# Linear-attention transformer layer followed by a top-two mixture-of-experts feed-forward

A Trainium2 kernel in raw Bass, and a series of changes to it. Each change is traced through the code, then its result is given.

The kernel walks eight batches of 512 tokens, and within a batch eight head pairs, one `step(b, p)` each. The tensor engine projects queries, keys and values, forms scores and states and, inside the same steps, runs the output projection two steps behind and the previous batch's feed-forward and gate. ScalarE evacuates PSUM, takes exponentials and GELUs and makes most high parts of the split operands; VectorE makes most low parts, the feature maps and the layer norms; GpSimd does sums, weight splits and scatters. Afterwards 39 tiles of routed rows pass through the experts and are summed per unit. The eight PSUM banks are reused for many purposes, and all order between engines and DMA queues comes from counted semaphores.

## The inputs

The reference program's inputs, by name, type and shape:

~~~text
L0_attn_x: float32 [8, 512, 128]
L0_attn_ln1_g: float32 [128]
L0_attn_ln1_b: float32 [128]
L0_attn_Wq: float32 [128, 1024]
L0_attn_Wk: float32 [128, 1024]
L0_attn_Wv: float32 [128, 1024]
L0_attn_Wo: float32 [1024, 128]
L0_attn_ln2_g: float32 [128]
L0_attn_ln2_b: float32 [128]
L0_attn_Wf1: float32 [128, 512]
L0_attn_Wf2: float32 [512, 128]
L0_ffn_gate_w: float32 [128, 8]
L0_ffn_gate_b: float32 [8]
L0_ffn_w1: float32 [8, 128, 512]
L0_ffn_b1: float32 [8, 512]
L0_ffn_w2: float32 [8, 512, 128]
L0_ffn_b2: float32 [8, 128]
~~~

## The kernel

This version passes the check below. Parts that the changes do not touch are left out, as marked.

~~~python
from contextlib import ExitStack
import concourse.bass as bass
from concourse import mybir
F32 = mybir.dt.float32
F32R = mybir.dt.float32r
BF16 = mybir.dt.bfloat16
U32 = mybir.dt.uint32
I32 = mybir.dt.int32
ALU = mybir.AluOpType
ACT = mybir.ActivationFunctionType
AX = mybir.AxisListType
P = 128
B, T, D = 8, 512, 128
CH = T // P
H, DH = 16, 64
PAIRS = H // 2
DV1 = DH + 1
NF = 4
F = NF * P
E = 8
TOKENS = B * T
EPS_LN = 1e-5
EPS_DEN = 1e-6
WIDE = 2 * P
REGION = TOKENS + WIDE
PAIR_ROWS = 2 * TOKENS
ROW = 132
TILES = 39
RING = 8
YRING = 6
EARLY = 17
DUMMY = TILES - PAIR_ROWS // WIDE
PAD_DEST = PAIR_ROWS
DUMMY_DEST = PAD_DEST + E * WIDE
WORK = 19
RESULTS = DUMMY_DEST + E * WIDE
TWO_ROWS = 2 * T * (B - 2)
SETTLED = TWO_ROWS // WIDE + E - 1
UNITS = [(b, 0, CH) for b in range(B - 2)] + [(b, c, CH // 2) for b in (B - 2, B - 1) for c in (0, CH // 2)]
TURN = list(range(10))
BY_PE = list(range(2, 10))
READ = 8
def build(nc, x_d, ln1_g, ln1_b, wq_d, wk_d, wv_d, wo_d, ln2_g, ln2_b, wf1_d, wf2_d,
          gate_w, gate_b, w1_d, b1_d, w2_d, b2_d, out_d):
    rows_d = nc.dram_tensor("routed_rows", (E * REGION + DUMMY * WIDE, ROW), F32, kind="Internal").ap()
    res_d = nc.dram_tensor("expert_results", (RESULTS, D), F32, kind="Internal").ap()
    x3_d = nc.dram_tensor("moe_input", (TOKENS, D), F32, kind="Internal").ap()
    with ExitStack() as ctx:
        def sb(name, shape, dt=F32):
            return ctx.enter_context(nc.sbuf_tensor(name, shape, dt))
        def sem(name):
            return ctx.enter_context(nc.semaphore(name))
# ... lines 53 to 77 left out
        PARTS = [(0, 0, P), (1, 0, P), (2, 0, 512), (0, P, 1024), (1, P, 1024), (2, 512, 1024)]
# ... lines 79 to 92 left out
        def chunks(ap):
            return ap.rearrange("p (c d) -> p c d", c=CH)
# ... lines 95 to 120 left out
        MS = TOKENS // WIDE
        gt32 = take(E * MS).rearrange("p (e m) -> p e m", e=E)
        REST = TILES - EARLY
# ... lines 124 to 185 left out
        def ps(name, n):
            return ctx.enter_context(nc.psum_tensor(name, [P, n * 512], F32))
        bkA, bkB, bkC = (ps(n, 1)[:, :] for n in ("bank_q", "bank_k", "bank_u"))
        sc_banks = ps("banks_sc", 2)[:, :]
        o_banks = ps("banks_o", 2)[:, :]
        bkY = ps("bank_y", 1)[:, :]
        bkE, bkF = sc_banks[:, 0:512], sc_banks[:, 512:1024]
        bkG, bkH = o_banks[:, 0:512], o_banks[:, 512:1024]
        bank = [bkA, bkB, bkC, bkE, bkF, bkG, bkH, bkY]
        ld_stage = [sem(f"ld_stage{n}") for n in range(2)]
        ld_wq, ld_wk, ld_wv, ld_wo, ld_cols, ld_gate, ld_w2_b1, ld_b2 = (
            sem(n) for n in ("ld_wq", "ld_wk", "ld_wv", "ld_wo", "ld_cols", "ld_gate", "ld_w2_b1", "ld_b2"))
        wof_hi, wof_lo = sem("wof_hi"), sem("wof_lo")
        ld_xln, ld_xres = sem("ld_xln"), sem("ld_xres")
        cst, cst_dve, whi, wlo, w1hi, w1lo = (sem(n) for n in ("cst", "cst_dve", "whi", "wlo", "w1hi", "w1lo"))
        q_mm, k_mm, v_mm, sc_mm, kt_mm, u_mm, o_mm, ot_mm, wo_mm = (
            sem(n) for n in ("q_mm", "k_mm", "v_mm", "sc_mm", "kt_mm", "u_mm", "o_mm", "ot_mm", "wo_mm"))
        q_relu, q_exp, k_relu, k_exp, v_sb, kt_sb, ot_hi, yT_sb = (
            sem(n) for n in ("q_relu", "q_exp", "k_relu", "k_exp", "v_sb", "kt_sb", "ot_hi", "yT_sb"))
        q_phi, k_phi, a_msk, s_part, s_sb, o_den, o_sb, ot_lo = (
            sem(n) for n in ("q_phi", "k_phi", "a_msk", "s_part", "s_sb", "o_den", "o_sb", "ot_lo"))
        ln_st, ln_mv, ln_ve, ln_r, ln_x = ([sem(f"{a}{n}") for n in range(3)]
# ... lines 208 to 226 left out
        LOW, HIGH = slice(0, DH), slice(DH, P)
        def by_chunk(rows):
            return rows.rearrange("(c p) d -> p c d", p=P)
        CST_ALL = 17
        PLAN_ROWS = 13
        PLAN_EARLY = PLAN_ROWS + 4
        PLAN_CLASSES = PLAN_EARLY + 5
        PLAN_PADS = PLAN_CLASSES + 2
        PLAN_DONE = PLAN_PADS + 16
        HALF = NF // 2
        TP_STEPS = 4
        RK_STEPS = 5
        def applied(u):
            return sum(UNITS[v][2] for v in TURN[:TURN.index(u) + 1])
        def unit_rows(u):
            ub, c, n = UNITS[u]
            return xc[:, ub, c:c + n, :]
        def unit_pairs(u, k):
            ub, c, n = UNITS[u]
            return z[ub][:, c:c + n, k, :]
        def unit_bank(u):
            bk = (bkB, bkY, bkF, bkC, bkE, bkA, bkH, bkG)[BY_PE.index(u)]
            n = UNITS[u][2]
            return bk[:, 0:n * P].rearrange("p (c d) -> p c d", c=n)
        def apart(eng):
            eng.wait_ge(nh_set, 1)
        block = ctx.enter_context(nc.Block())
        @block.sync
        def _(sp):
            def load_x(tile, b, done):
                sp.dma_start(tile, by_chunk(x_d[b])).then_inc(done, 16)
            load_x(xln, 0, ld_xln)
            sp.dma_start(w_in[0], wq_d).then_inc(ld_wq, 16)
            sp.dma_start(w_in[1], wk_d).then_inc(ld_wk, 16)
            sp.dma_start(stage[:, 0, :], wf1_d).then_inc(ld_stage[0], 16)
            sp.dma_start(stage[:, 1, :].rearrange("p (t n) -> p t n", t=NF),
                         wf2_d.rearrange("(t p) n -> p t n", p=P)).then_inc(ld_stage[1], 16)
            def load_xln(b):
                sp.wait_ge(f1_mm, b)
                load_x(xln, b, ld_xln)
            def sequence(b):
                if b > 0:
                    sp.wait_ge(xx_sb, b)
                    load_x(xres, b, ld_xres)
                if b + 2 < B:
                    load_xln(b + 2)
                if b + 2 < E:
# ... lines 274 to 277 left out
            def store_x3(b):
                sp.wait_ge(ln_x[2], b + 1)
                sp.dma_start(by_chunk(x3_d[b * T:(b + 1) * T, :]), routed[:, :, 0, 0:D]).then_inc(x3_st, 16)
            load_xln(1)
            load_x(xres, 0, ld_xres)
            sp.wait_ge(wof_lo, 3)
            for e in range(2):
                sp.dma_start(stage[:, e, :], w1_d[e]).then_inc(ld_stage[e], 16)
            sp.wait_ge(wlo, len(PARTS))
            sp.dma_start(w2[:, :].rearrange("p (e t n) -> p e t n", e=E, t=NF),
                         w2_d.rearrange("e (t p) n -> p e t n", p=P)).then_inc(ld_w2_b1, 16)
            sp.dma_start(b1_cols[:, :].rearrange("p (e f) -> p e f", e=E),
                         b1_d.rearrange("e (f p) -> p e f", p=P), allow_slow_non_contiguous=True).then_inc(ld_w2_b1, 16)
            for b in range(B):
                sequence(b)
# ... lines 293 to 299 left out
            sp.wait_ge(w1lo, E)
            sp.dma_start(b2_rows, b2_d.rearrange("e f -> (e f)").partition_broadcast(P)).then_inc(ld_b2, 16)
            sp.wait_ge(plan, PLAN_ROWS)
            sp.wait_ge(sct, 16 * 2 * CH * (B - 2))
            sp.wait_ge(k_phi, PAIRS * B)
            for t in range(EARLY - 1):
                load_tile(t)
# ... lines 307 to 320 left out
            def load_unit(u):
                b, c, n = UNITS[u]
                at = 2 * (b * T + c * P)
                sp.dma_start(z[b][:, c:c + n, :, :], res_d[at:at + 2 * n * P, :].rearrange(
                    "(c p k) d -> p c k d", p=P, k=2)).then_inc(ld_z[u], 16)
            def store_unit(u):
                b, c, n = UNITS[u]
                sp.wait_ge(c_out, applied(u))
                sp.dma_start(out_d[b, c * P:(c + n) * P, :].rearrange("(c p) d -> p c d", p=P),
                             unit_rows(u)).then_inc(out_st, 16)
# ... lines 331 to 340 left out
        def _(pe):
            def split3(out, w, wcols, m, mcols, first=True, last=True):
                pe.matmul(out, w[0][:, wcols], m[0][:, mcols], start=first, stop=False)
                pe.matmul(out, w[1][:, wcols], m[0][:, mcols], start=False, stop=False)
                return pe.matmul(out, w[0][:, wcols], m[1][:, mcols], start=False, stop=last)
            def blk(c, n=P):
                return slice(c * n, (c + 1) * n)
            ALLT = slice(0, T)
            def turn(out, src):
                for c in range(CH):
                    mm = pe.transpose(out[:, blk(c)], src(c), ident[:, :])
                return mm
            def q_proj(par, p):
                split3(bkA[:, :], wq, blk(p), hT[par], ALLT).then_inc(q_mm, 1)
            def k_proj(par, p):
                split3(bkB[:, :], wk, blk(p), hT[par], ALLT).then_inc(k_mm, 1)
            def v_proj(par, half, c, bk=bkE):
                h, out = hT[par], bk[:, :]
                pe.matmul(out, h[0][:, blk(c)], wv[0][:, blk(half, 512)], start=True, stop=False)
                pe.matmul(out, h[1][:, blk(c)], wv[0][:, blk(half, 512)], start=False, stop=False)
                pe.matmul(out, h[0][:, blk(c)], wv[1][:, blk(half, 512)], start=False, stop=True).then_inc(v_mm, 1)
            def front_t(b):
                pe.wait_ge(ln_x[0], b + 1)
                for c in range(CH):
                    if c % 2 == 0:
                        mm = pe.transpose(bkB[:, blk(c)], xln[:, c, :], ident)
                    else:
                        mm = pe.matmul(bkB[:, blk(c)], xln[:, c, :], exchange, start=True, stop=True)
                mm.then_inc(f1_mm, 1)
            def otr(g):
                pe.wait_ge(o_sb, g + 1)
                turn(bkF, lambda c: on[:, c, :]).then_inc(ot_mm, 1)
            def wo_acc(g):
                p = g % PAIRS
                pe.wait_ge(ot_lo, g + 1)
                if p == 0 and g > 0:
                    pe.wait_ge(yT_sb, g // PAIRS)
                split3(bkY[:, :], wo, blk(p), oT, ALLT, first=(p == 0), last=(p == PAIRS - 1)).then_inc(wo_mm, 1)
            def y_t(b, out):
                pe.wait_ge(yT_sb, b + 1)
                turn(out, lambda c: colT[:, blk(c)]).then_inc(yt_mm, 1)
            def h2_t(b, out):
                pe.wait_ge(ln_x[1], b + 1)
                turn(out, lambda c: x1[:, c, :]).then_inc(h2_mm, 1)
            def ffn1(b, f, out):
                if f == 0:
                    pe.wait_ge(h2_lo, b + 1)
                split3(out[:, :], wf1, blk(f), h2T, ALLT).then_inc(ff1_mm, 1)
            def ffn2(b, out):
                for f in range(NF):
                    pe.wait_ge(g_lo, b * NF + f + 1)
                    g = [gT[0][:, f, :], gT[1][:, f, :]]
                    mm = split3(out[:, :], wf2, blk(f), g, ALLT, first=(f == 0), last=(f == NF - 1))
                mm.then_inc(ff2_mm, 1)
            def y2_t(b, out):
                pe.wait_ge(y2_sb, b + 1)
                turn(out, lambda c: colT[:, blk(c)]).then_inc(y2_mm, 1)
            def x3_t(b, out):
                pe.wait_ge(ln_x[2], b + 1)
                turn(out, lambda c: routed[:, c, 0, 0:D]).then_inc(x3_mm, 1)
            def gate(b, out):
                pe.wait_ge(x3T_sb, b + 1)
                for c in range(CH):
                    mm = pe.matmul(out[:, blk(c, E)], colT[:, blk(c)], gw[:, :], start=True, stop=True)
                mm.then_inc(gate_mm, 1)
            def ranks(b, out):
                pe.wait_ge(tp, (b + 1) * TP_STEPS)
                flat = chosen[:, :, :].rearrange("p c e -> p (c e)")
                pe.matmul(out[:, 0:CH * E], before[:, :], flat, start=True, stop=False)
                for c in range(1, CH):
                    pe.matmul(out[:, c * E:CH * E], ones_b[:, :], flat[:, 0:(CH - c) * E], start=False,
                              stop=(c == CH - 1))
                for c in range(CH):
                    mm = pe.matmul(out[:, CH * E:(CH + 1) * E], ones_b[:, :], chosen[:, c, :], start=(c == 0),
                                   stop=(c == CH - 1))
                mm.then_inc(rank_mm, 1)
            HEADS = [slice(h * DH, (h + 1) * DH) for h in range(2)]
            def columns(g):
                b, p = g // PAIRS, g % PAIRS
                pe.wait_ge(kt_sb, g + 1)
                pe.wait_ge(v_sb, 2 * CH * b + (CH if p < PAIRS // 2 else 2 * CH))
                for c in range(CH - 1):
                    for h, hs in enumerate(HEADS):
                        mm = pe.matmul(bkC[hs, blk(c, DV1)], ktok[:, c, hs],
                                       va[:, c, 2 * p + h, :], start=True, stop=True)
                mm.then_inc(u_mm, 1)
                pe.wait_ge(a_msk, g + 1)
                for c in range(CH):
                    for h in range(2):
                        for rows in HEADS:
                            pe.matmul((bkG, bkH)[h][rows, blk(c, DV1)], am[h][:, c, rows],
                                      va[:, c, 2 * p + h, :], start=(c == 0), stop=False)
            def across(g):
                cur = g % 2
                pe.wait_ge(s_sb, g + 1)
                for c in range(1, CH):
                    if c == 2 and g + 1 < B * PAIRS:
                        pe.wait_ge(v_sb, min(CH + g + 1, 2 * CH * B))
                    for n, rows in enumerate(HEADS):
                        for h, hs in enumerate(HEADS):
                            mm = pe.matmul((bkG, bkH)[h][rows, blk(c, DV1)], qT[cur][hs, blk(2 * c + n, DH)],
                                           state[hs, c - 1, :], start=False, stop=(c == CH - 1))
                mm.then_inc(o_mm, 1)
            def scores(g):
                def part(c, n, queries):
                    at = slice(c * P + queries.start, c * P + queries.stop)
                    for h, hs in enumerate(HEADS):
                        mm = pe.matmul((bkE, bkF)[h][HEADS[n], at], kT[g % 2][hs, blk(2 * c + n, DH)],
                                       qT[g % 2][hs, at], start=True, stop=True)
                    return mm
                for c in range(0, CH, 2):
                    part(c, 0, slice(0, P))
                    part(c + 1, 1, slice(0, P))
                    part(c, 1, HIGH)
                    mm = part(c + 1, 0, LOW)
                mm.then_inc(sc_mm, 1)
            def keys_t(g):
                for c in range(CH - 1):
                    mm = pe.transpose(bkC[:, blk(c)], kT[g % 2][:, blk(c)], ident[:, :])
                mm.then_inc(kt_mm, 1)
            def a_free(g):
                pe.wait_ge(q_phi, min(g + 2, B * PAIRS))
            def b_free(g):
                pe.wait_ge(k_phi, min(g + 2, B * PAIRS))
            def step(b, p):
                g = b * PAIRS + p
                first, last = b == 0, b == B - 1
                nxt = g + 1 < B * PAIRS
                npar, np_ = (g + 1) // PAIRS % 2, (g + 1) % PAIRS
                if g > 0:
                    columns(g - 1)
                    if p == 2 and not first:
                        a_free(g - 1)
                        y_t(b - 1, bkA)
                    if p == 3 and not last:
                        b_free(g - 1)
                        front_t(b + 1)
                    across(g - 1)
                if g == 0:
                    pe.wait_ge(k_phi, 1)
                if g > 1:
                    pe.wait_ge(ot_lo, g - 1)
                if p == 4 and not first:
                    pe.wait_ge(gelu_sb, b * NF)
                scores(g)
                if p != 3:
                    keys_t(g)
                if not first:
                    if p == 3:
                        h2_t(b - 1, bkC)
                    if p == 5:
                        y2_t(b - 1, bkB)
                    if p == 6:
                        x3_t(b - 1, bkB)
                if p == 1 and g > 1:
                    wo_acc(g - 2)
                if nxt:
                    a_read = {2: [(x1_sb, b)], 5: [(y2_sb, b)], 7: [(lg_sb, b)]}.get(p, [])
                    if p == 0 and b > 1:
                        a_read = [(cnt_sb, b)]
                    for what, count in a_read:
                        if not first:
                            pe.wait_ge(what, count)
                    if g == 0:
                        pe.wait_ge(wlo, 5)
                    q_proj(npar, np_)
                if p in (5, 6):
                    wo_acc(g - 2)
                if nxt:
                    if p == 3 and not last:
                        pe.wait_ge(h32_sb, b + 2)
                    b_read = {5: [(s3_sb, b)], 6: [(x3T_sb, b)]}.get(p, [])
                    for what, count in b_read:
                        if not first:
                            pe.wait_ge(what, count)
                    k_proj(npar, np_)
                if g == 2:
                    pe.wait_ge(wof_lo, 1)
                if g > 1 and p not in (1, 5, 6):
                    wo_acc(g - 2)
                if p == 3:
                    if not first:
                        pe.wait_ge(h232_sb, b)
                    keys_t(g)
                pe.wait_ge(a_msk, g + 1)
                if g == 0:
                    pe.wait_ge(wlo, 6)
                if p < CH:
                    v_proj(b % 2, 1, p)
# ... lines 530 to 534 left out
                if not first:
                    if p == 3:
# ... lines 537 to 539 left out
                        ffn1(b - 1, 1, bkB)
                        pe.wait_ge(v_sb, CH + g + 1)
                        ffn1(b - 1, 2, bkE)
                        pe.wait_ge(ot_lo, g)
                        ffn1(b - 1, 3, bkF)
                    if p == 4:
                        a_free(g)
                        ffn2(b - 1, bkA)
                    if p == 6:
                        a_free(g)
                        gate(b - 1, bkA)
                    if p == 7 and not last:
                        a_free(g)
                        ranks(b - 1, bkA)
            pe.wait_ge(cst, 3)
            front_t(0)
            pe.wait_ge(cst, CST_ALL)
            pe.wait_ge(h_lo, 1)
            pe.wait_ge(wlo, 1)
            q_proj(0, 0)
            pe.wait_ge(wlo, 2)
            k_proj(0, 0)
            pe.wait_ge(wlo, 3)
            for c in range(CH):
                v_proj(0, 0, c, (bkC, bkE, bkF, bkG)[c])
            pe.wait_ge(v_sb, CH)
            for b in range(B):
                for p in range(PAIRS):
                    step(b, p)
            X, L, Y, R, S = bank[0], bank[2:4], bank[5:7], bank[1], bank[7]
            def expert(t):
                return pe.value_load(tile_e[0:1, t:t + 1], min_val=0, max_val=E - 1)
            def rows_t(t):
                n = t % RING
                if t >= 1:
                    pe.wait_ge(xt_lo, t)
                pe.wait_ge(ld_xg[n], 16 * (t // RING + 1))
                for k in range(2):
                    mm = pe.transpose(X[:, blk(k)], xg[n][:, k, 0:D], ident[:, :])
                mm.then_inc(xt_mm, 1)
            def layer1(t):
                pe.wait_ge(w1_now_hi, t + 1)
# ... lines 582 to 584 left out
                for f in range(NF):
                    if t >= 1 and f % HALF == 0:
                        pe.wait_ge((ht_a, ht_v)[f // HALF], t)
                    out = L[f // 2][:, blk(f % 2, WIDE)]
                    split3(out, w1_now[t % 2], blk(f), a, slice(0, WIDE)).then_inc(l1_mm, 1)
            def layer2(t):
                if t >= 2:
# ... lines 592 to 594 left out
                for k in range(2):
                    for f in range(NF):
                        mm = pe.matmul(Y[t % 2][:, blk(k)], hTe[t % 2][:, f, blk(k)],
                                       w2[:, bass.ds(e[t] * F + f * D, D)], start=(f == 0), stop=(f == NF - 1))
                mm.then_inc(l2_mm, 1)
                if t + 1 == EARLY:
                    pe.wait_ge(plan, PLAN_DONE)
                if t + 1 < TILES:
                    e[t + 1] = expert(t + 1)
            def unit_sum(u):
# ... lines 605 to 607 left out
                pe.matmul(out, ident[:, :], unit_pairs(u, 1), start=False, stop=False)
                pe.matmul(out, ident[:, :], unit_rows(u), start=False, stop=True).then_inc(c_mm, 1)
            b = B - 1
            def ffn1_three():
                for f, bk in enumerate((bkF, R, S)):
                    ffn1(b, f, bk)
            def ffn1_last():
                pe.wait_ge(gelu_sb, b * NF + 1)
                ffn1(b, NF - 1, bkF)
            def x3_tail():
                pe.wait_ge(y2_sb, B)
                x3_t(b, R)
            def gate_tail():
                pe.wait_ge(s3_sb, B)
                gate(b, S)
# ... lines 623 to 683 left out
            pe.wait_ge(yb_sb, TILES)
            for u in BY_PE[-2:]:
                unit_sum(u)
        @block.scalar
        def _(act):
            def copy(out, src):
                return act.activation(out, src, ACT.Copy)
            def y_copy(b):
                act.wait_ge(wo_mm, PAIRS * (b + 1))
                to, at = (a.rearrange("p (c m j) -> p c m j", m=2, j=P) for a in (colT, bkY[:, :]))
                copy(to[:, :, 0, :], at[:, :, 0, :])
                copy(to[:, :, 1, 0:DH], at[:, :, 1, DH:P])
                copy(to[:, :, 1, DH:P], at[:, :, 1, 0:DH]).then_inc(yT_sb, 1)
            def front_scale(b, reuse):
                act.wait_ge(f1_mm, b + 1)
                if reuse:
                    act.wait_ge(h_lo, b)
                act.activation(h32, bkB[:, :], ACT.Identity, bias=cols[:, 1:2], scale=cols[:, 0:1]).then_inc(h32_sb, 1)
            def front_high(b, par):
                act.wait_ge(h32_sb, b + 1)
                copy(hT[par][0][:, :], h32).then_inc(h_hi, 1)
            def scale2(b, src):
                act.wait_ge(h2_mm, b + 1)
                act.activation(h232, src[:, :], ACT.Identity, bias=cols[:, 3:4], scale=cols[:, 2:3]).then_inc(h232_sb, 1)
            def h2_copy(b):
                act.wait_ge(h232_sb, b + 1)
                copy(h2T[0][:, :], h232).then_inc(h2_hi, 1)
            def gelus(b, fs, banks):
                for f in fs:
                    act.wait_ge(ff1_mm, b * NF + f + 1)
                    act.activation(g32[f], banks[f][:, :], ACT.Gelu).then_inc(gelu_sb, 1)
            def exp_table():
                act.activation(probe[:, 1:2], probe[:, 0:1], ACT.Exp)
            def y2_copy(b, src):
                act.wait_ge(ff2_mm, b + 1)
                copy(colT, src[:, :]).then_inc(y2_sb, 1)
            def x3_copy(b, src):
                act.wait_ge(x3_mm, b + 1)
                copy(colT, src[:, :]).then_inc(x3T_sb, 1)
            def gate_exp(b):
                act.wait_ge(lg_st, 2 * (b + 1))
                act.activation(pe_[:, :, :], lg[:, :, :], ACT.Exp).then_inc(ex_sb, 1)
            def ot_high(g):
                act.wait_ge(ot_mm, g + 1)
                copy(oT[0][:, :], bkF[:, :]).then_inc(ot_hi, 1)
            def ktok_copy(g):
                act.wait_ge(kt_mm, g + 1)
                copy(ktok[:, 0:CH - 1, :], bkC[:, 0:(CH - 1) * P].rearrange("p (c d) -> p c d", c=CH - 1)
                     ).then_inc(kt_sb, 1)
            def w1_high(e):
                act.wait_ge(ld_stage[e % 2], 16 * (e // 2 + 2))
                copy(w1[0][:, e * F:(e + 1) * F], stage[:, e % 2, :]).then_inc(w1hi, 1)
            def q_exps(g):
                act.wait_ge(q_mm, g + 1)
                act.activation(e_q, bkA[:, :], ACT.Relu, scale=-1.0).then_inc(q_relu, 1)
                act.wait_ge(q_relu, g + 1)
                act.activation(e_q, e_q, ACT.Exp, scale=-1.0).then_inc(q_exp, 1)
            def k_exps(g):
                act.wait_ge(k_mm, g + 1)
                act.activation(e_k, bkB[:, :], ACT.Relu, scale=-1.0).then_inc(k_relu, 1)
                act.wait_ge(k_relu, g + 1)
                act.activation(e_k, e_k, ACT.Exp, scale=-1.0).then_inc(k_exp, 1)
            def v_copy(n, half, c, bk=bkE):
                act.wait_ge(v_mm, n)
                copy(va[:, c, half * 8:(half + 1) * 8, 0:DH],
                     bk[:, :].rearrange("p (h j) -> p h j", h=8)).then_inc(v_sb, 1)
            def step(b, p):
                g = b * PAIRS + p
                first, last = b == 0, b == B - 1
                nxt = g + 1 < B * PAIRS
                if not first:
                    if p == 4:
                        gelus(b - 1, range(NF), (bkA, bkB, bkE, bkF))
                        exp_table()
                    if p == 5:
                        y2_copy(b - 1, bkA)
                    if p == 6:
                        x3_copy(b - 1, bkB)
                    if p == 7:
                        gate_exp(b - 1)
                if p == 3 and not last:
                    front_scale(b + 1, True)
                    front_high(b + 1, 1 - b % 2)
                if p != 3:
                    ktok_copy(g)
                if p == 1 and not first:
                    y_copy(b - 1)
                if p == 3 and not first:
                    scale2(b - 1, bkC)
                if nxt:
                    q_exps(g + 1)
                if p == 3 and not first:
                    h2_copy(b - 1)
                if nxt:
                    k_exps(g + 1)
                if p < CH:
                    v_copy(g + CH + 1, 1, p)
                elif not last:
                    v_copy(g + CH + 1, 0, p - CH)
                if g > 0:
                    ot_high(g - 1)
                if p == 2:
                    w1_high(b)
                if p == 3:
                    ktok_copy(g)
                if last and p >= CH:
                    act.wait_ge(plan, PLAN_ROWS)
                    for t in (2 * (p - CH), 2 * (p - CH) + 1):
                        e[t] = expert(t)
            e = {}
            def expert(t):
                return act.value_load(tile_e[0:1, t:t + 1], min_val=0, max_val=E - 1)
            act.dma_start(cols[:, 0:1], ln1_g.rearrange("(p o) -> p o", o=1)).then_inc(ld_cols, 16)
            act.dma_start(cols[:, 1:2], ln1_b.rearrange("(p o) -> p o", o=1)).then_inc(ld_cols, 16)
            act.dma_start(w_in[2], wv_d).then_inc(ld_wv, 16)
            act.dma_start(cols[:, 2:3], ln2_g.rearrange("(p o) -> p o", o=1)).then_inc(ld_gate, 16)
            act.dma_start(cols[:, 3:4], ln2_b.rearrange("(p o) -> p o", o=1)).then_inc(ld_gate, 16)
            act.dma_start(w_in[3].rearrange("p (t n) -> p t n", t=PAIRS),
                          wo_d.rearrange("(t p) n -> p t n", p=P)).then_inc(ld_wo, 16)
            act.dma_start(gw[:], gate_w).then_inc(ld_gate, 16)
            act.dma_start(gb[:], gate_b.partition_broadcast(P)).then_inc(ld_gate, 16)
            def part_high(n):
                m, a, z_ = PARTS[n]
                copy((wq, wk, wv)[m][0][:, a:z_], w_in[m][:, a:z_]).then_inc(whi, 1)
            act.wait_ge(ld_wq, 16)
            part_high(0)
            act.wait_ge(ld_wk, 16)
            part_high(1)
            act.wait_ge(ld_wv, 16)
            part_high(2)
            act.wait_ge(ld_cols, 16 * 2)
            front_scale(0, False)
            front_high(0, 0)
            part_high(3)
            q_exps(0)
            k_exps(0)
            part_high(4)
            part_high(5)
            act.wait_ge(cst_dve, 1)
            for c in (2, 3):
                v_copy(c + 1, 0, c, (bkC, bkE, bkF, bkG)[c])
            act.wait_ge(ld_gate, 16 * 4)
            for b in range(B):
                for p in range(PAIRS):
                    step(b, p)
            X, L, R, S = bank[0], bank[2:4], bank[1], bank[7]
            b = B - 1
            def rows_hi(t):
                if t >= 2:
                    act.wait_ge(l1_mm, NF * (t - 1))
                act.wait_ge(xt_mm, t + 1)
                copy(xT[t % 2][0][:, :], X[:, 0:WIDE]).then_inc(xt_hi, 1)
            def hidden_relu(t):
                act.wait_ge(l1_mm, NF * t + HALF)
                for f in range(HALF):
                    ins = act.activation(hTe[t % 2][:, f, :], L[0][:, f * WIDE:(f + 1) * WIDE], ACT.Relu,
                                         bias=b1_cols[:, bass.ds(e[t] * NF + f, 1)])
                ins.then_inc(ht_a, 1)
            def w1_stage(t):
                if t >= 2:
                    act.wait_ge(l1_mm, NF * (t - 1))
                copy(w1_now[t % 2][1][:, :], w1[1][:, bass.ds(e[t] * F, F)]).then_inc(w1_now_lo, 1)
                if READ <= t + 1 < TILES and t + 1 != EARLY:
                    e[t + 1] = expert(t + 1)
            def weigh(t):
# ... lines 849 to 852 left out
                for k in range(2):
                    ins = act.activation(yw[t % YRING][:, k, :], yb[t % 2][:, k, :], ACT.Copy, scale=xg[n][:, k, D + 1:D + 2])
                ins.then_inc(yw_sb, 1)
            def h2_tail():
                scale2(b, S)
                h2_copy(b)
# ... lines 859 to 865 left out
            def load_x3(i):
                act.dma_start(xc[:, i, :, :], x3_d[i * T:(i + 1) * T, :].rearrange("(c p) d -> p c d", p=P)
                              ).then_inc(ld_x3, 16)
# ... lines 869 to 940 left out
        def _(dve):
            e = {}
            def expert(t):
                return dve.value_load(tile_e[0:1, t:t + 1], min_val=0, max_val=E - 1)
            def f32(ap):
                return ap.bitcast(F32)
            def low(out, whole, high):
                return dve.tensor_tensor(out, whole, f32(high), ALU.subtract)
            def ln_stats(k, src, i):
                for c in range(CH):
                    ins = dve.bn_stats(stats[k][:, c, :], src[:, c, :])
                ins.then_inc(ln_st[k], 1)
                apart(dve)
                dve.wait_ge(ln_st[k], i + 1)
                for c in range(CH):
                    ins = dve.bn_aggr(mv[k][:, c, :], stats[k][:, c, :])
                ins.then_inc(ln_mv[k], 1)
            def ln_apply(k, out, src, i):
                dve.wait_ge(ln_r[k], i + 1)
                for c in range(CH):
                    ins = dve.tensor_scalar(out(c), src[:, c, :], mv[k][:, c, 0:1], rstd[k][:, c:c + 1],
                                            ALU.subtract, ALU.mult)
                ins.then_inc(ln_x[k], 1)
            def bank_chunks(bk):
                return bk[:, :].rearrange("p (c d) -> p c d", c=CH)
            def front_stats(b):
                dve.wait_ge(ld_xln, 16 * (b + 1))
                ln_stats(0, xln, b)
            def front_apply(b):
                ln_apply(0, lambda c: xln[:, c, :], xln, b)
            def front_low(b, par):
                dve.wait_ge(h_hi, b + 1)
                dve.wait_ge(h32_sb, b + 1)
                low(hT[par][1][:, :], h32, hT[par][0][:, :]).then_inc(h_lo, 1)
            def residual1(b, src):
                dve.wait_ge(yt_mm, b + 1)
                dve.wait_ge(ld_xres, 16 * (b + 1))
                dve.tensor_tensor(x1, bank_chunks(src), xres, ALU.add).then_inc(x1_sb, 1)
            def stats1(b):
                dve.wait_ge(x1_sb, b + 1)
                ln_stats(1, x1, b)
            def norm2(b):
                dve.wait_ge(xx_sb, b + 1)
                ln_apply(1, lambda c: x1[:, c, :], x1, b)
            def low2(b):
                dve.wait_ge(h2_hi, b + 1)
                dve.wait_ge(h232_sb, b + 1)
                low(h2T[1][:, :], h232, h2T[0][:, :]).then_inc(h2_lo, 1)
            def g_high(b, fs):
                for f in fs:
                    dve.wait_ge(gelu_sb, b * NF + f + 1)
                    dve.tensor_copy(gT[0][:, f, :], g32[f]).then_inc(g_hi, 1)
            def residual2(b, src):
                dve.wait_ge(y2_mm, b + 1)
                dve.tensor_tensor(xx1, bank_chunks(src), xx1, ALU.add).then_inc(s3_sb, 1)
            def stats2(b):
                dve.wait_ge(s3_sb, b + 1)
                ln_stats(2, xx1, b)
            def norm3(b):
                ln_apply(2, lambda c: routed[:, c, 0, 0:D], xx1, b)
            def logits(b, src):
                dve.wait_ge(gate_mm, b + 1)
                dve.tensor_tensor(lg[:, :, :], src[:, 0:CH * E].rearrange("p (c e) -> p c e", c=CH),
# ... lines 1004 to 1047 left out
            def phi(out, pre, e):
                return dve.scalar_tensor_tensor(out=out, in0=pre[:, :], scalar=0.0, in1=e, op0=ALU.max, op1=ALU.add)
            def q_phis(g, gp):
                dve.wait_ge(q_exp, g + 1)
                phi(qT[gp], bkA, e_q).then_inc(q_phi, 1)
            def k_phis(g, gp):
                dve.wait_ge(k_exp, g + 1)
                phi(kT[gp], bkB, e_k).then_inc(k_phi, 1)
            def ot_low(g):
                dve.wait_ge(ot_hi, g + 1)
                low(oT[1][:, :], bkF[:, :], oT[0][:, :]).then_inc(ot_lo, 1)
# ... lines 1059 to 1088 left out
            def w1_low(e):
                dve.wait_ge(w1hi, e + 1)
                low(w1[1][:, e * F:(e + 1) * F], stage[:, e % 2, :], w1[0][:, e * F:(e + 1) * F]).then_inc(w1lo, 1)
# ... lines 1092 to 1160 left out
            def then(ins):
                planned[0] += 1
                ins.then_inc(plan, 1)
                dve.wait_ge(plan, planned[0])
            def tiles_by_expert(rows, out):
                then(dve.tensor_tensor(gt32[:, :, :], rows[:, :].unsqueeze(2).broadcast_to([P, E, MS]),
                                       m32[:, :].unsqueeze(1).broadcast_to([P, E, MS]), ALU.is_gt))
                then(dve.tensor_reduce(out, gt32[:, :, :], AX.X, ALU.add))
# ... lines 1169 to 1192 left out
            def plan_experts():
                experts_of(le, EARLY, ntc[:, :], nt[:, :])
            def plan_rows():
                rows_of(le, 0, EARLY)
                assert planned[0] == PLAN_ROWS
# ... lines 1198 to 1216 left out
            def fill_padding():
                then(dve.tensor_copy(pads[:, :, :, D].bitcast(U32), padf[:, 0:E, :]))
            def plan_padding():
                then(dve.tensor_scalar(padi[:, :], base[:, :], pcol[:, 0:1], None, ALU.add))
                assert planned[0] == PLAN_PADS, planned
            dve.memset(start[:, 2 * E:2 * E + 1], 0.0)
            dve.memset(probe[:, :], 0.0)
            dve.memset(neg_half[:, :], -0.5).then_inc(nh_set, 1)
            dve.memset(den[:, :], 1.0).then_inc(cnt_sb, 1)
            dve.memset(va[:, :, :, DH:DV1], 1.0).then_inc(cst_dve, 1)
            def part_low(n):
                m, a, z_ = PARTS[n]
                dve.wait_ge(whi, n + 1)
                w = (wq, wk, wv)[m]
                low(w[1][:, a:z_], w_in[m][:, a:z_], w[0][:, a:z_]).then_inc(wlo, 1)
            def v_first(c, bk):
                dve.wait_ge(v_mm, c + 1)
                dve.tensor_copy(va[:, c, 0:8, 0:DH], bk[:, :].rearrange("p (h j) -> p h j", h=8)).then_inc(v_sb, 1)
            front_stats(0)
            front_apply(0)
            for n in range(3):
                part_low(n)
            front_low(0, 0)
            part_low(3)
            dve.wait_ge(cst, CST_ALL)
            dve.tensor_scalar(base[:, :], iota_e[:, :], float(REGION), None, ALU.mult)
            q_phis(0, 0)
            v_first(0, bkC)
            k_phis(0, 0)
            v_first(1, bkE)
            part_low(4)
            part_low(5)
            dve.wait_ge(dmy_st, 16)
            for b in range(B):
                for p in range(PAIRS):
                    step(b, p)
            X, L, Y, R, S = bank[0], bank[2:4], bank[5:7], bank[1], bank[7]
            b = B - 1
            def rows_lo(t):
                dve.wait_ge(xt_hi, t + 1)
                low(xT[t % 2][1][:, :], X[:, 0:WIDE], xT[t % 2][0][:, :]).then_inc(xt_lo, 1)
# ... lines 1258 to 1263 left out
            def hidden_relu(t):
                dve.wait_ge(l1_mm, NF * (t + 1))
                for f in range(HALF, NF):
                    ins = dve.tensor_scalar(hTe[t % 2][:, f, :], L[1][:, (f - HALF) * WIDE:(f - HALF + 1) * WIDE],
                                            b1_cols[:, bass.ds(e[t] * NF + f, 1)], 0.0, ALU.add, ALU.max)
                ins.then_inc(ht_v, 1)
            def bias2(t):
                if t >= 2:
# ... lines 1272 to 1276 left out
            def residual1_tail():
                residual1(b, R)
                stats1(b)
            def g_parts(f):
                dve.wait_ge(gelu_sb, b * NF + f + 1)
                dve.tensor_copy(gT[0][:, f, :], g32[f]).then_inc(g_hi, 1)
                dve.wait_ge(g_hi, b * NF + f + 1)
                low(gT[1][:, f, :], g32[f], gT[0][:, f, :]).then_inc(g_lo, 1)
            def residual2_tail():
                residual2(b, S)
                stats2(b)
            def unit_first(u):
                dve.wait_ge(ld_z[u], 16)
                dve.tensor_tensor(unit_rows(u), unit_rows(u), unit_pairs(u, 0), ALU.add).then_inc(z_sum, 1)
            def unit_second(u, nth):
                dve.wait_ge(z_sum, nth)
                dve.tensor_tensor(unit_rows(u), unit_rows(u), unit_pairs(u, 1), ALU.add).then_inc(c_sb, 1)
                dve.wait_ge(c_sb, nth)
# ... lines 1295 to 1416 left out
            def count(v):
                return v if isinstance(v, int) else pool.snap(pool.to_reg(v))
# ... lines 1419 to 1426 left out
            def twice(b):
                nth = count(b + 1)
                apart(pool)
                pool.wait_ge(x1_sb, nth)
                pool.tensor_tensor(xx1, x1, xres, ALU.add).then_inc(xx_sb, 1)
# ... lines 1432 to 1449 left out
            def routed_free(b):
                pool.wait_ge(sct, 2 * CH * 16 * b)
                pool.wait_ge(x3_st, 16 * b)
# ... lines 1453 to 1492 left out
            def split_rest(n, w, src):
                pool.tensor_copy(w[0][:, :], src).then_inc(wof_hi, 1)
                pool.wait_ge(wof_hi, n + 1)
                pool.tensor_tensor(w[1][:, :], src, w[0][:, :].bitcast(F32), ALU.subtract).then_inc(wof_lo, 1)
# ... lines 1497 to 1501 left out
                def paced(c):
                    if b > 1:
                        pool.wait_ge(sc_mm, b * PAIRS + c + 1)
                        scatter_chunk(b - 2, c)
# ... lines 1506 to 1534 left out
            def scatter_two(bs, c):
                scatter_chunk(bs, c)
                scatter_chunk(bs, c + 1)
# ... lines 1538 to 1564 left out
_INS = ["L0_attn_x", "L0_attn_ln1_g", "L0_attn_ln1_b", "L0_attn_Wq", "L0_attn_Wk", "L0_attn_Wv", "L0_attn_Wo",
        "L0_attn_ln2_g", "L0_attn_ln2_b", "L0_attn_Wf1", "L0_attn_Wf2", "L0_ffn_gate_w", "L0_ffn_gate_b",
        "L0_ffn_w1", "L0_ffn_b1", "L0_ffn_w2", "L0_ffn_b2"]
def kernel(**inputs):
# ... lines 1569 to 1573 left out
    for name in _INS:
        a = np.ascontiguousarray(inputs[name])
        arrays[f"in_{name}"] = a
        args.append(nc.dram_tensor(f"in_{name}", a.shape, mybir.dt.from_np(a.dtype), kind="ExternalInput").ap())
    args.append(nc.dram_tensor("out", (B, T, D), F32, kind="ExternalOutput").ap())
# ... lines 1579 to 1582 left out
~~~

## The check

Each version is built for the chip and then run in the instruction-level simulator with its race detector on. The run must end, and the outputs must be finite and agree with the reference within bounds. A version can fail by a data race (a PSUM bank conflict among them), a semaphore race, a deadlock, NaN or inf, wrong values, a read of memory that it has not written, or a refusal by the build. The simulator fills memory that was never written with NaN and refuses most reads of bytes that still belong to an earlier tile.

## Change 1, to the kernel above

~~~diff
--- before.py
+++ after.py
@@ -256,11 +256,19 @@
             def load_x(tile, b, done):
                 sp.dma_start(tile, by_chunk(x_d[b])).then_inc(done, 16)
             load_x(xln, 0, ld_xln)
-            sp.dma_start(w_in[0], wq_d).then_inc(ld_wq, 16)
-            sp.dma_start(w_in[1], wk_d).then_inc(ld_wk, 16)
+            sp.dma_start(w_in[0][:, 0:P], wq_d[:, 0:P]).then_inc(ld_wq, 16)
+            sp.dma_start(w_in[1][:, 0:P], wk_d[:, 0:P]).then_inc(ld_wk, 16)
+            sp.dma_start(w_in[0][:, P:H * DH], wq_d[:, P:H * DH]).then_inc(ld_wq, 16)
+            sp.dma_start(w_in[1][:, P:H * DH], wk_d[:, P:H * DH]).then_inc(ld_wk, 16)
+            sp.dma_start(w_in[3].rearrange("p (t n) -> p t n", t=PAIRS),
+                         wo_d.rearrange("(t p) n -> p t n", p=P)).then_inc(ld_wo, 16)
             sp.dma_start(stage[:, 0, :], wf1_d).then_inc(ld_stage[0], 16)
             sp.dma_start(stage[:, 1, :].rearrange("p (t n) -> p t n", t=NF),
                          wf2_d.rearrange("(t p) n -> p t n", p=P)).then_inc(ld_stage[1], 16)
+            sp.dma_start(cols[:, 2:3], ln2_g.rearrange("(p o) -> p o", o=1)).then_inc(ld_gate, 16)
+            sp.dma_start(cols[:, 3:4], ln2_b.rearrange("(p o) -> p o", o=1)).then_inc(ld_gate, 16)
+            sp.dma_start(gw[:], gate_w).then_inc(ld_gate, 16)
+            sp.dma_start(gb[:], gate_b.partition_broadcast(P)).then_inc(ld_gate, 16)
             def load_xln(b):
                 sp.wait_ge(f1_mm, b)
                 load_x(xln, b, ld_xln)
@@ -360,8 +368,8 @@
                 pe.matmul(out, h[1][:, blk(c)], wv[0][:, blk(half, 512)], start=False, stop=False)
                 pe.matmul(out, h[0][:, blk(c)], wv[1][:, blk(half, 512)], start=False, stop=True).then_inc(v_mm, 1)
             def front_t(b):
-                pe.wait_ge(ln_x[0], b + 1)
                 for c in range(CH):
+                    pe.wait_ge(ln_x[0], c + 1 if b == 0 else CH + b)
                     if c % 2 == 0:
                         mm = pe.transpose(bkB[:, blk(c)], xln[:, c, :], ident)
                     else:
@@ -483,6 +491,8 @@
                 if p == 4 and not first:
                     pe.wait_ge(gelu_sb, b * NF)
                 scores(g)
+                if g == 0:
+                    v_proj(0, 0, CH - 1, bkY)
                 if p != 3:
                     keys_t(g)
                 if not first:
@@ -502,7 +512,7 @@
                         if not first:
                             pe.wait_ge(what, count)
                     if g == 0:
-                        pe.wait_ge(wlo, 5)
+                        pe.wait_ge(wlo, 4)
                     q_proj(npar, np_)
                 if p in (5, 6):
                     wo_acc(g - 2)
@@ -513,6 +523,8 @@
                     for what, count in b_read:
                         if not first:
                             pe.wait_ge(what, count)
+                    if g == 0:
+                        pe.wait_ge(wlo, 5)
                     k_proj(npar, np_)
                 if g == 2:
                     pe.wait_ge(wof_lo, 1)
@@ -560,9 +572,8 @@
             pe.wait_ge(wlo, 2)
             k_proj(0, 0)
             pe.wait_ge(wlo, 3)
-            for c in range(CH):
-                v_proj(0, 0, c, (bkC, bkE, bkF, bkG)[c])
-            pe.wait_ge(v_sb, CH)
+            for c in range(CH - 1):
+                v_proj(0, 0, c, (bkC, bkG, bkH)[c])
             for b in range(B):
                 for p in range(PAIRS):
                     step(b, p)
@@ -795,13 +806,10 @@
                 return act.value_load(tile_e[0:1, t:t + 1], min_val=0, max_val=E - 1)
             act.dma_start(cols[:, 0:1], ln1_g.rearrange("(p o) -> p o", o=1)).then_inc(ld_cols, 16)
             act.dma_start(cols[:, 1:2], ln1_b.rearrange("(p o) -> p o", o=1)).then_inc(ld_cols, 16)
-            act.dma_start(w_in[2], wv_d).then_inc(ld_wv, 16)
-            act.dma_start(cols[:, 2:3], ln2_g.rearrange("(p o) -> p o", o=1)).then_inc(ld_gate, 16)
-            act.dma_start(cols[:, 3:4], ln2_b.rearrange("(p o) -> p o", o=1)).then_inc(ld_gate, 16)
-            act.dma_start(w_in[3].rearrange("p (t n) -> p t n", t=PAIRS),
-                          wo_d.rearrange("(t p) n -> p t n", p=P)).then_inc(ld_wo, 16)
-            act.dma_start(gw[:], gate_w).then_inc(ld_gate, 16)
-            act.dma_start(gb[:], gate_b.partition_broadcast(P)).then_inc(ld_gate, 16)
+            for at in (slice(0, T), slice(T, 2 * T)):
+                act.dma_start(w_in[2][:, at], wv_d[:, at]).then_inc(ld_wv, 16)
+            act.wait_ge(nh_set, 1)
+            exp_table()
             def part_high(n):
                 m, a, z_ = PARTS[n]
                 copy((wq, wk, wv)[m][0][:, a:z_], w_in[m][:, a:z_]).then_inc(whi, 1)
@@ -814,14 +822,17 @@
             act.wait_ge(ld_cols, 16 * 2)
             front_scale(0, False)
             front_high(0, 0)
+            act.wait_ge(ld_wq, 16 * 2)
             part_high(3)
             q_exps(0)
             k_exps(0)
+            act.wait_ge(ld_wk, 16 * 2)
             part_high(4)
+            act.wait_ge(cst_dve, 1)
+            v_copy(3, 0, 2, bkH)
+            act.wait_ge(ld_wv, 16 * 2)
             part_high(5)
-            act.wait_ge(cst_dve, 1)
-            for c in (2, 3):
-                v_copy(c + 1, 0, c, (bkC, bkE, bkF, bkG)[c])
+            v_copy(4, 0, 3, bkY)
             act.wait_ge(ld_gate, 16 * 4)
             for b in range(B):
                 for p in range(PAIRS):
@@ -955,19 +966,20 @@
                 for c in range(CH):
                     ins = dve.bn_aggr(mv[k][:, c, :], stats[k][:, c, :])
                 ins.then_inc(ln_mv[k], 1)
-            def ln_apply(k, out, src, i):
+            def ln_apply(k, out, src, i, each=False):
                 dve.wait_ge(ln_r[k], i + 1)
                 for c in range(CH):
                     ins = dve.tensor_scalar(out(c), src[:, c, :], mv[k][:, c, 0:1], rstd[k][:, c:c + 1],
                                             ALU.subtract, ALU.mult)
-                ins.then_inc(ln_x[k], 1)
+                    if each or c == CH - 1:
+                        ins.then_inc(ln_x[k], 1)
             def bank_chunks(bk):
                 return bk[:, :].rearrange("p (c d) -> p c d", c=CH)
             def front_stats(b):
                 dve.wait_ge(ld_xln, 16 * (b + 1))
                 ln_stats(0, xln, b)
             def front_apply(b):
-                ln_apply(0, lambda c: xln[:, c, :], xln, b)
+                ln_apply(0, lambda c: xln[:, c, :], xln, b, each=(b == 0))
             def front_low(b, par):
                 dve.wait_ge(h_hi, b + 1)
                 dve.wait_ge(h32_sb, b + 1)
@@ -1243,7 +1255,7 @@
             q_phis(0, 0)
             v_first(0, bkC)
             k_phis(0, 0)
-            v_first(1, bkE)
+            v_first(1, bkG)
             part_low(4)
             part_low(5)
             dve.wait_ge(dmy_st, 16)
~~~

The change splits the first weight loads into slices counted on `ld_wq`, `ld_wk` and `ld_wv`, moves other loads to the sync queue, and re-banks and reorders the first `v_proj` calls. Two things are to be checked: whether `ld_wq` at 16 proves that the first slice has landed, and whether `keys_t(0)` writes `bkC` only after `v_first(0, bkC)` has read it.

SP issues `sp.dma_start(w_in[0][:, 0:P], wq_d[:, 0:P]).then_inc(ld_wq, 16)` and, two transfers later, the load of `w_in[0][:, P:H * DH]` on the same `ld_wq`, with no wait between. ACT runs `act.wait_ge(ld_wq, 16)`, then `part_high(0)` reads columns 0 to 127. The Trainium skill's DMA page says that the 16 engines finish independently, each posting its own +1. Engine 0 posting for both transfers and engines 1 to 14 for the first make 16 while engine 15's partitions 92–95 and 124–127 have not landed. So 16 can be met by either load and proves neither. `ld_wk` and `ld_wv` are counted alike.

`v_first(0, bkC)` stands before `k_phis(0, 0)` on VectorE, whose queue is strict FIFO, and `pe.wait_ge(k_phi, 1)` precedes `keys_t(0)`, so `bkC` is safe.

The re-banking also removes the whole-bank `v_proj` writes of `bkE` and `bkF` before `scores(0)`, which fills three of four 64-by-64 quarters per chunk. Any read of the fourth quarter lies behind the first weights, hence behind the `ld_wq` wait.

Verdict: it fails with a semaphore race.

Result: the version failed with a semaphore race.

~~~text
SemaphoreRace: Activation (I-9175) waits for semaphore $102 ld_wq >= 16, which can be met by SP (I-53) (incremented it to 16) and also by SP (I-55) (incremented it to 32): on hardware the wait may pass after either.
~~~

## Change 2, to the kernel above

~~~diff
--- before.py
+++ after.py
@@ -195,6 +195,7 @@
         ld_stage = [sem(f"ld_stage{n}") for n in range(2)]
         ld_wq, ld_wk, ld_wv, ld_wo, ld_cols, ld_gate, ld_w2_b1, ld_b2 = (
             sem(n) for n in ("ld_wq", "ld_wk", "ld_wv", "ld_wo", "ld_cols", "ld_gate", "ld_w2_b1", "ld_b2"))
+        ld_rest = [sem(f"ld_rest_{w}") for w in ("wq", "wk", "wv")]
         wof_hi, wof_lo = sem("wof_hi"), sem("wof_lo")
         ld_xln, ld_xres = sem("ld_xln"), sem("ld_xres")
         cst, cst_dve, whi, wlo, w1hi, w1lo = (sem(n) for n in ("cst", "cst_dve", "whi", "wlo", "w1hi", "w1lo"))
@@ -256,11 +257,19 @@
             def load_x(tile, b, done):
                 sp.dma_start(tile, by_chunk(x_d[b])).then_inc(done, 16)
             load_x(xln, 0, ld_xln)
-            sp.dma_start(w_in[0], wq_d).then_inc(ld_wq, 16)
-            sp.dma_start(w_in[1], wk_d).then_inc(ld_wk, 16)
+            sp.dma_start(w_in[0][:, 0:P], wq_d[:, 0:P]).then_inc(ld_wq, 16)
+            sp.dma_start(w_in[1][:, 0:P], wk_d[:, 0:P]).then_inc(ld_wk, 16)
+            sp.dma_start(w_in[0][:, P:H * DH], wq_d[:, P:H * DH]).then_inc(ld_rest[0], 16)
+            sp.dma_start(w_in[1][:, P:H * DH], wk_d[:, P:H * DH]).then_inc(ld_rest[1], 16)
+            sp.dma_start(w_in[3].rearrange("p (t n) -> p t n", t=PAIRS),
+                         wo_d.rearrange("(t p) n -> p t n", p=P)).then_inc(ld_wo, 16)
             sp.dma_start(stage[:, 0, :], wf1_d).then_inc(ld_stage[0], 16)
             sp.dma_start(stage[:, 1, :].rearrange("p (t n) -> p t n", t=NF),
                          wf2_d.rearrange("(t p) n -> p t n", p=P)).then_inc(ld_stage[1], 16)
+            sp.dma_start(cols[:, 2:3], ln2_g.rearrange("(p o) -> p o", o=1)).then_inc(ld_gate, 16)
+            sp.dma_start(cols[:, 3:4], ln2_b.rearrange("(p o) -> p o", o=1)).then_inc(ld_gate, 16)
+            sp.dma_start(gw[:], gate_w).then_inc(ld_gate, 16)
+            sp.dma_start(gb[:], gate_b.partition_broadcast(P)).then_inc(ld_gate, 16)
             def load_xln(b):
                 sp.wait_ge(f1_mm, b)
                 load_x(xln, b, ld_xln)
@@ -360,8 +369,8 @@
                 pe.matmul(out, h[1][:, blk(c)], wv[0][:, blk(half, 512)], start=False, stop=False)
                 pe.matmul(out, h[0][:, blk(c)], wv[1][:, blk(half, 512)], start=False, stop=True).then_inc(v_mm, 1)
             def front_t(b):
-                pe.wait_ge(ln_x[0], b + 1)
                 for c in range(CH):
+                    pe.wait_ge(ln_x[0], c + 1 if b == 0 else CH + b)
                     if c % 2 == 0:
                         mm = pe.transpose(bkB[:, blk(c)], xln[:, c, :], ident)
                     else:
@@ -483,6 +492,8 @@
                 if p == 4 and not first:
                     pe.wait_ge(gelu_sb, b * NF)
                 scores(g)
+                if g == 0:
+                    v_proj(0, 0, CH - 1, bkY)
                 if p != 3:
                     keys_t(g)
                 if not first:
@@ -502,7 +513,7 @@
                         if not first:
                             pe.wait_ge(what, count)
                     if g == 0:
-                        pe.wait_ge(wlo, 5)
+                        pe.wait_ge(wlo, 4)
                     q_proj(npar, np_)
                 if p in (5, 6):
                     wo_acc(g - 2)
@@ -513,6 +524,8 @@
                     for what, count in b_read:
                         if not first:
                             pe.wait_ge(what, count)
+                    if g == 0:
+                        pe.wait_ge(wlo, 5)
                     k_proj(npar, np_)
                 if g == 2:
                     pe.wait_ge(wof_lo, 1)
@@ -552,6 +565,8 @@
                         a_free(g)
                         ranks(b - 1, bkA)
             pe.wait_ge(cst, 3)
+            for bk in (bkE, bkF):
+                turn(bk, lambda c: ident)
             front_t(0)
             pe.wait_ge(cst, CST_ALL)
             pe.wait_ge(h_lo, 1)
@@ -690,10 +705,7 @@
                 return act.activation(out, src, ACT.Copy)
             def y_copy(b):
                 act.wait_ge(wo_mm, PAIRS * (b + 1))
-                to, at = (a.rearrange("p (c m j) -> p c m j", m=2, j=P) for a in (colT, bkY[:, :]))
-                copy(to[:, :, 0, :], at[:, :, 0, :])
-                copy(to[:, :, 1, 0:DH], at[:, :, 1, DH:P])
-                copy(to[:, :, 1, DH:P], at[:, :, 1, 0:DH]).then_inc(yT_sb, 1)
+                copy(colT, bkY[:, :]).then_inc(yT_sb, 1)
             def front_scale(b, reuse):
                 act.wait_ge(f1_mm, b + 1)
                 if reuse:
@@ -814,14 +826,17 @@
             act.wait_ge(ld_cols, 16 * 2)
             front_scale(0, False)
             front_high(0, 0)
+            act.wait_ge(ld_rest[0], 16)
             part_high(3)
             q_exps(0)
             k_exps(0)
+            act.wait_ge(ld_rest[1], 16)
             part_high(4)
+            act.wait_ge(cst_dve, 1)
+            v_copy(3, 0, 2, bkH)
+            act.wait_ge(ld_rest[2], 16)
             part_high(5)
-            act.wait_ge(cst_dve, 1)
-            for c in (2, 3):
-                v_copy(c + 1, 0, c, (bkC, bkE, bkF, bkG)[c])
+            v_copy(4, 0, 3, bkY)
             act.wait_ge(ld_gate, 16 * 4)
             for b in range(B):
                 for p in range(PAIRS):
@@ -955,19 +970,20 @@
                 for c in range(CH):
                     ins = dve.bn_aggr(mv[k][:, c, :], stats[k][:, c, :])
                 ins.then_inc(ln_mv[k], 1)
-            def ln_apply(k, out, src, i):
+            def ln_apply(k, out, src, i, each=False):
                 dve.wait_ge(ln_r[k], i + 1)
                 for c in range(CH):
                     ins = dve.tensor_scalar(out(c), src[:, c, :], mv[k][:, c, 0:1], rstd[k][:, c:c + 1],
                                             ALU.subtract, ALU.mult)
-                ins.then_inc(ln_x[k], 1)
+                    if each or c == CH - 1:
+                        ins.then_inc(ln_x[k], 1)
             def bank_chunks(bk):
                 return bk[:, :].rearrange("p (c d) -> p c d", c=CH)
             def front_stats(b):
                 dve.wait_ge(ld_xln, 16 * (b + 1))
                 ln_stats(0, xln, b)
             def front_apply(b):
-                ln_apply(0, lambda c: xln[:, c, :], xln, b)
+                ln_apply(0, lambda c: xln[:, c, :], xln, b, each=(b == 0))
             def front_low(b, par):
                 dve.wait_ge(h_hi, b + 1)
                 dve.wait_ge(h32_sb, b + 1)
@@ -1243,7 +1259,7 @@
             q_phis(0, 0)
             v_first(0, bkC)
             k_phis(0, 0)
-            v_first(1, bkE)
+            v_first(1, bkG)
             part_low(4)
             part_low(5)
             dve.wait_ge(dmy_st, 16)
~~~

The change slices the first weight loads, adds `ld_rest`, adds loads to the sync queue, adds one early `v_proj` into `bkY`, moves three copies of early `v_proj` results to other banks, adds warm-up transposes, and makes `y_copy` one straight copy. Two things are to be checked: whether every `ld_rest` semaphore that is waited on receives its 16, and whether `colT` holds each chunk's tokens in the order that `residual1` needs.

`ld_rest` exists only in this diff, and SP's loads add 16 to `ld_rest[0]` and to `ld_rest[1]`. ACT's load remains `act.dma_start(w_in[2], wv_d).then_inc(ld_wv, 16)`, so `act.wait_ge(ld_rest[2], 16)` is never met. As for `colT`, the removed copies swapped the column halves of chunks 1 and 3, which `front_t` forms with `exchange`; the straight copy leaves them swapped against `xres`. These are two faults, but `y_copy(0)` needs `wo_mm` 8, and something comes before both.

The loads added to SP were not taken off ACT. The `w_in[3]` load from `wo_d` is the sixth transfer on SP and the sixth on ACT, with no `wait_ge` before either. Both write all of `w_in[3]` and add 16 to `ld_wo`. By the Trainium skill's DMA page only a waited completion semaphore orders two DMAs, and ACT waits on none, so the two writes race before ACT reaches `ld_rest[2]`.

Both carry the same bytes, so the overlap alone would not harm a chip, but 16 on `ld_wo` can now be eight engines of each and proves neither.

Verdict: it fails with a data race.

Result: the version failed with a data race.

~~~text
RaceCondition: Single-core race (core 0)
WRITE(w2) without proper synchronization with prior op WRITE(w2) that updates ld_wo to 16, but this WRITE only waited on ld_wo >= 0. Both are SDMA packets (numbered per (queue, engine) ring, over the whole run, in the order their producers registered them): prior is packets on HWDGE queue of SP (qSPDynamicHW) engines 0,1,2,3,4,5,6,7,8,9,10,11,12,13,14,15 (#5 on engine 0); current is packets on HWDGE queue of Activation (qActDynamicHW) engines 0,1,2,3,4,5,6,7,8,9,10,11,12,13,14,15 (#5 on engine 0): different DMA queues, and nothing but a waited semaphore orders packets across queues. Remedy: wa [cut]
[cut]
~~~

## Change 3, to the kernel above

~~~diff
--- before.py
+++ after.py
@@ -434,25 +434,18 @@
                 cur = g % 2
                 pe.wait_ge(s_sb, g + 1)
                 for c in range(1, CH):
-                    if c == 2 and g + 1 < B * PAIRS:
-                        pe.wait_ge(v_sb, min(CH + g + 1, 2 * CH * B))
                     for n, rows in enumerate(HEADS):
                         for h, hs in enumerate(HEADS):
                             mm = pe.matmul((bkG, bkH)[h][rows, blk(c, DV1)], qT[cur][hs, blk(2 * c + n, DH)],
                                            state[hs, c - 1, :], start=False, stop=(c == CH - 1))
                 mm.then_inc(o_mm, 1)
             def scores(g):
-                def part(c, n, queries):
-                    at = slice(c * P + queries.start, c * P + queries.stop)
-                    for h, hs in enumerate(HEADS):
-                        mm = pe.matmul((bkE, bkF)[h][HEADS[n], at], kT[g % 2][hs, blk(2 * c + n, DH)],
-                                       qT[g % 2][hs, at], start=True, stop=True)
-                    return mm
-                for c in range(0, CH, 2):
-                    part(c, 0, slice(0, P))
-                    part(c + 1, 1, slice(0, P))
-                    part(c, 1, HIGH)
-                    mm = part(c + 1, 0, LOW)
+                cur = g % 2
+                for c in range(CH):
+                    for n, rows in enumerate(HEADS):
+                        for h, hs in enumerate(HEADS):
+                            mm = pe.matmul((bkE, bkF)[h][rows, blk(c)], kT[cur][hs, blk(2 * c + n, DH)],
+                                           qT[cur][hs, blk(c)], start=True, stop=True)
                 mm.then_inc(sc_mm, 1)
             def keys_t(g):
                 for c in range(CH - 1):
~~~

The change makes `scores` compute every key-half by query block of each chunk in plain order, and removes the `v_sb` wait from `across`. Two things are to be checked: whether `scores(g)` writes `bkE` only after `v_copy` has read the preceding `v_proj` out of it, for every `g`, and whether each block written to `bkE` and `bkF` reaches `am` correctly masked.

Step g - 1 can end with a `v_proj` into `bkE`, which `v_copy` reads on ACT. For g of 2 and more, `pe.wait_ge(ot_lo, g - 1)` precedes `scores(g)`. That count follows `ot_high(g - 2)`, which ACT issues after the `v_copy` of step g - 1 on a strict FIFO queue, so `bkE` is free.

For g = 1 that wait is skipped by `if g > 1`. Step 0 ends with `v_proj(b % 2, 1, p)`, `v_mm` 5, read by `v_copy(5, 1, 0)`. Step 1 then awaits `kt_sb` 1, set by `ktok_copy(0)` ahead of that copy; `v_sb` 4 and `a_msk` 1, both already awaited before this `v_proj`; and `s_sb` 1, which stands for `state`. The copy's own count is `v_sb` 5, and the removed line in `across(0)` awaited it. `scores(1)` begins by writing `bkE` partitions 0 to 63 while ACT may be reading all 128. The Trainium skill's PSUM page makes that a collision in one bank and quadrant.

The masking is no obstacle: the quarter that `scores` used to skip held leftover bank contents, so `am` already had to discard it.

Verdict: it fails with a data race.

Result: the version failed with a data race.

~~~text
PsumBankConflict: PSUM bank conflict (core 0): PE WRITE(banks_sc) and the earlier Activation READ(banks_sc) both use PSUM bank 3, partitions 0-31, and nothing orders them: the earlier instruction is Activation instruction #28 and engine PE is only synchronized with Activation instructions through #27. Two engines may not access one 2048-byte PSUM bank within the same 32-partition quadrant at the same time, reads included and whether or not their bytes overlap (here partitions 0-127 on Activation and 0-63 on PE): the bank is one single-ported RAM per partition and the hardware does not arbitrate. On trn2 the NEFF runs to completion and NRT reports TRAINIUM_NC_ERROR_TYPE_PSUM_COLLISION (NRT_EXEC_COMPLETED_WITH_ERR, code 1004), a colliding read can return corrupted data and a colliding Activation or DVE write is mostly dropped; measured for every pairing of a PE write, an Activation read or write and a DVE read or write in one block, clean across quadrants and across banks. Order the two with a semaphore wait, or put them on different banks. (neuron-cc's scheduler fences such pairs, in a pass concourse does not run; Tile serializes the accesses to each PSUM bank.)
[cut]
~~~

## Change 4, to the kernel above

~~~diff
--- before.py
+++ after.py
@@ -551,7 +551,7 @@
                     if p == 7 and not last:
                         a_free(g)
                         ranks(b - 1, bkA)
-            pe.wait_ge(cst, 3)
+            pe.wait_ge(cst, 2)
             front_t(0)
             pe.wait_ge(cst, CST_ALL)
             pe.wait_ge(h_lo, 1)
@@ -690,10 +690,7 @@
                 return act.activation(out, src, ACT.Copy)
             def y_copy(b):
                 act.wait_ge(wo_mm, PAIRS * (b + 1))
-                to, at = (a.rearrange("p (c m j) -> p c m j", m=2, j=P) for a in (colT, bkY[:, :]))
-                copy(to[:, :, 0, :], at[:, :, 0, :])
-                copy(to[:, :, 1, 0:DH], at[:, :, 1, DH:P])
-                copy(to[:, :, 1, DH:P], at[:, :, 1, 0:DH]).then_inc(yT_sb, 1)
+                copy(colT, bkY[:, :]).then_inc(yT_sb, 1)
             def front_scale(b, reuse):
                 act.wait_ge(f1_mm, b + 1)
                 if reuse:
~~~

The change lowers the tensor engine's wait before `front_t(0)` from `cst` 3 to 2, and replaces the three copies of `y_copy` with one straight copy of `bkY`. Two things are to be checked: whether `cst` at 2 covers all constants that `front_t(0)` reads, `exchange` included, and whether `colT` holds each chunk's tokens in the order that `residual1` adds to `xres`.

`front_t(0)` reads `xln`, `ident` and, for chunks 1 and 3, `exchange`, behind `cst` at 2 and `pe.wait_ge(ln_x[0], b + 1)`. The lines that raise `cst` are not printed, and this wait guards a single call, for batch 0. The second place is settled without it.

Odd chunks pass through `exchange` into `hT`, and from there into q, k, v and the columns of `bkY`. `scores` shows the order: in an even chunk `part(c, 1, HIGH)` restricts key half 1, in an odd chunk `part(c + 1, 0, LOW)` restricts half 0. So half 0 of chunks 1 and 3 holds the later 64 tokens. The removed copies moved columns `DH:P` of those blocks to `0:DH` and back.

With `copy(colT, bkY[:, :])`, column 128 of `colT` holds token 192. `y_t` transposes with `ident`, so partition 0 of chunk 1 receives token 192's output. `residual1` adds it to `xres`, loaded by `by_chunk` in natural order, where that partition is token 128. In each batch so copied, 256 of 512 tokens get another token's attention output, and `x1` carries the error into the norms, feed-forward and gate.

Verdict: it gives wrong values.

Result: the version gave wrong values.

~~~text
output 0 (8, 512, 128): relative error 2.262e-02 (under 2e-2 is asked for); farthest at (7, 414, 125): 0.7881615161895752 for -0.5396273136138916
~~~
